# A change to a kernel

A Trainium2 kernel in raw Bass. Each change is traced through the code before it is run; then its result is given, and at the end why.

## The inputs

The reference program's inputs, by name, type and shape:

~~~text
dense_ctx: float32 [2048, 16]
ids: int32 [2048, 32]
tbl_0: float32 [1000, 128]
tbl_1: float32 [12500, 128]
tbl_2: float32 [1000, 128]
tbl_3: float32 [1000, 128]
tbl_4: float32 [1250, 128]
tbl_5: float32 [12500, 128]
tbl_6: float32 [125000, 128]
tbl_7: float32 [1000, 128]
tbl_8: float32 [1250, 128]
tbl_9: float32 [12500, 128]
tbl_10: float32 [1000, 128]
tbl_11: float32 [1000, 128]
tbl_12: float32 [1250, 128]
tbl_13: float32 [1000, 128]
tbl_14: float32 [12500, 128]
tbl_15: float32 [12500, 128]
tbl_16: float32 [1000, 128]
tbl_17: float32 [1000, 128]
tbl_18: float32 [12500, 128]
tbl_19: float32 [1000, 128]
tbl_20: float32 [1000, 128]
tbl_21: float32 [1000, 128]
tbl_22: float32 [1000, 128]
tbl_23: float32 [1000, 128]
tbl_24: float32 [1000, 128]
tbl_25: float32 [12500, 128]
tbl_26: float32 [12500, 128]
tbl_27: float32 [12500, 128]
tbl_28: float32 [1000, 128]
tbl_29: float32 [1000, 128]
tbl_30: float32 [1000, 128]
tbl_31: float32 [1000, 128]
W_top1: float32 [512, 512]
b_top1: float32 [512]
W_top2: float32 [512, 256]
b_top2: float32 [256]
W_top3: float32 [256, 1]
~~~

## The kernel

This version passes the check below.

~~~python
from contextlib import ExitStack
import concourse.bass as bass
from concourse import mybir
F32 = mybir.dt.float32
F32R = mybir.dt.float32r
I32 = mybir.dt.int32
ALU = mybir.AluOpType
ACT = mybir.ActivationFunctionType
P = 128
N_FEAT = 32
N_DENSE = 16
HALF = N_FEAT // 2
N_SEL = 12
SEL_ROWS = 1000
SEL_K = 8
SEL_P = SEL_ROWS // SEL_K
SEL_P16 = SEL_P // 16 * 16
K_HALF = SEL_K // 2
N_GATH = N_FEAT - N_SEL
CHUNK = 4
CHUNKS = [(c, min(CHUNK, N_GATH - c)) for c in range(0, N_GATH, CHUNK)]
NC = len(CHUNKS)
PAIR = 2 * P
Q = P // 4
UNITS = N_SEL // 2
UNIT_SLOTS = 2
HALF_SLOTS = 3
RAW_SLOTS = 4
def feature_slots(shapes):
    small = [f for f in range(N_FEAT) if shapes[f][0] == SEL_ROWS]
    selected = small[:N_SEL]
    return selected, [f for f in range(N_FEAT) if f not in selected]
def weight_rows(slots):
    def pair(a, b):
        i, j = sorted((slots[a], slots[b]))
        return i * N_FEAT - i * (i + 1) // 2 + j - i - 1
    n_pairs = N_FEAT * (N_FEAT - 1) // 2
    rows = []
    for g in range(HALF):
        for f in range(N_FEAT):
            h = f - HALF
            if f < HALF:
                rows.append(pair(f, g + HALF))
            elif h < g:
                rows.append(pair(f, g + HALF))
            elif h > g:
                rows.append(pair(g, h))
            else:
                rows.append(n_pairs + g)
    return rows
def dlrm_tower(nc, dense, ids, ids_selected, tables_selected, tables_gathered,
               w1, b1, w2, b2, w3, identity, row_numbers, upper_mask, out):
    n_samples = ids.shape[0]
    n_tiles = n_samples // P
    n_pairs = n_tiles // 2
    last = n_pairs - 1
    h1_n, h2_n = w2.shape
    K1, K2, K3 = w1.shape[0] // P, h1_n // P, h2_n // P
    assert n_pairs >= 3 and (K1, K2, K3) == (4, 4, 2) and NC == 5 and UNITS == 6 and n_pairs >= 4
    with ExitStack() as ctx:
        def sb(name, shape, dt=F32):
            return ctx.enter_context(nc.sbuf_tensor(name, shape, dt))
        def psum(name, shape, dt=F32):
            return ctx.enter_context(nc.psum_tensor(name, shape, dt))
        def sem(name):
            return ctx.enter_context(nc.semaphore(name))
        rows_T = sb("rows_T", [P, 2, P, N_FEAT])
        table_hi = sb("table_hi", [P, N_SEL, SEL_K, P], F32R)
        table_lo = sb("table_lo", [P, N_SEL, SEL_K, P], F32R)
        gathered = sb("gathered", [P, 2, N_GATH, P])
        onehot = sb("onehot", [P, HALF_SLOTS, K_HALF, 2, PAIR], F32R)
        id_rows = sb("id_rows", [P, UNIT_SLOTS, 2, PAIR], I32)
        tile_ids = sb("tile_ids", [P, n_tiles, N_GATH], I32)
        dense_sb = sb("dense_sb", [P, n_tiles, N_DENSE])
        ident = sb("ident", [P, P])
        row_no = sb("row_no", [P, SEL_K])
        mask = sb("mask", [P, HALF, HALF], I32)
        pairs = sb("pairs", [P, 2, N_FEAT, N_FEAT])
        w1_sb = sb("w1_sb", [P, K1, h1_n])
        w2_sb = sb("w2_sb", [P, K2, h2_n])
        vectors = sb("vectors", [P, K2 + 2 * K3])
        b1_sb, b2_sb, w3_sb = vectors[:, 0:K2], vectors[:, K2:K2 + K3], vectors[:, K2 + K3:]
        x0 = sb("x0", [P, K1, PAIR])
        x1 = sb("x1", [P, K2, PAIR])
        x2 = x0[:, 0:K3, :]
        y_sb = x1[:, 0, 0:2 * Q].rearrange("p (t s) -> p t s", t=2)
        raw_slots = [pairs[:, 0, :, :].rearrange("p g f -> p (g f)"),
                     pairs[:, 1, :, :].rearrange("p g f -> p (g f)"),
                     x0[:, :, :].rearrange("p k s -> p (k s)"),
                     x1[:, :, :].rearrange("p k s -> p (k s)")]
        def raw(f):
            return raw_slots[f % RAW_SLOTS]
        sel_ps = psum("sel_ps", [P, 2, 2, PAIR])
        gram_ps = psum("gram_ps", [P, 4 * 16 * N_FEAT])
        work_ps = psum("work_ps", [P, 2, CHUNK, P])
        chunk_bank = [0, 1, 1, 0, 0, 1, 0, 1, 0, 1]
        pairs_bank = [0, 1]
        def layer_ps(bank, n):
            return work_ps[:, bank, 2 * n:2 * n + 2, :].rearrange("p a s -> p (a s)")
        def doubles():
            return gram_ps[:, :].rearrange("p (s a g) -> p s a g", a=2, g=N_FEAT)
        def singles():
            return gram_ps[:, 0:P * N_FEAT // 4].rearrange("p (s g) -> p s g", g=N_FEAT)
        row_no_in = sem("row_no_in")
        ident_in = sem("ident_in")
        consts_in = sem("consts_in")
        weights_in = sem("weights_in")
        table_in = [sem(f"table_in{f}") for f in range(N_SEL)]
        id_row_in = [sem(f"id_row_in{s}") for s in range(UNIT_SLOTS)]
        first_ids_in = sem("first_ids_in")
        tile_ids_in = sem("tile_ids_in")
        chunk_in = [[sem(f"chunk_in{b}_{c}") for c in range(NC)] for b in range(2)]
        hi_ready = sem("hi_ready")
        table_ready = sem("table_ready")
        onehot_ready = sem("onehot_ready")
        onehot_used = sem("onehot_used")
        sel_moved = sem("sel_moved")
        chunk_turned = sem("chunk_turned")
        chunk_moved = sem("chunk_moved")
        gram_done = sem("gram_done")
        gram_read = sem("gram_read")
        pairs_merged = sem("pairs_merged")
        pairs_ready = sem("pairs_ready")
        x0_done = sem("x0_done")
        x0_ready = sem("x0_ready")
        x1_done = sem("x1_done")
        x1_ready = sem("x1_ready")
        x2_done = sem("x2_done")
        x2_ready = sem("x2_ready")
        y_done = sem("y_done")
        y_ready = sem("y_ready")
        out_stored = sem("out_stored")
        def at(i, o, per_pair, more=0):
            return i * per_pair + (o * per_pair + more)
        def out_rows(first):
            return out[:, bass.ds(first, PAIR)].rearrange("o (t q s) -> (o q) t s", t=2, q=4)
        def known_first(i, o):
            return isinstance(i, int) and i + o == 0
        block = ctx.enter_context(nc.Block())
        @block.sync
        def _(sp):
            def load_id_rows(i, o, u):
                slot = u % UNIT_SLOTS
                if u >= UNIT_SLOTS:
                    sp.wait_ge(onehot_ready, at(i, o, 2 * UNITS, 2 * (u - UNIT_SLOTS + 1)))
                elif not known_first(i, o):
                    sp.wait_ge(onehot_ready, at(i, o - 1, 2 * UNITS, 2 * (u + UNITS - UNIT_SLOTS + 1)))
                rows = ids_selected[2 * u:2 * u + 2, bass.ds(at(i, o, PAIR), PAIR)]
                sp.dma_start(id_rows[:, slot, :, :], rows.unsqueeze(0).broadcast_to([P, 2, PAIR])
                             ).then_inc(id_row_in[slot], 16)
            def load_table(f):
                if f >= RAW_SLOTS:
                    sp.wait_ge(table_ready, f - RAW_SLOTS + 1)
                sp.dma_start(raw(f)[0:SEL_P16, :], tables_selected[f, 0:SEL_P16, :]).then_inc(table_in[f], 16)
                sp.dma_start(raw(f)[SEL_P16:SEL_P, :], tables_selected[f, SEL_P16:SEL_P, :]
                             ).then_inc(table_in[f], 16)
            sp.dma_start(row_no[:, :], row_numbers).then_inc(row_no_in, 16)
            load_id_rows(0, 0, 0)
            load_table(0)
            load_table(1)
            load_id_rows(0, 0, 1)
            load_table(2)
            sp.dma_start(ident[:, :], identity).then_inc(ident_in, 16)
            load_table(3)
            for u in range(2, UNITS):
                load_table(2 * u)
                load_id_rows(0, 0, u)
                load_table(2 * u + 1)
            sp.dma_start(mask[:, :, :], upper_mask).then_inc(consts_in, 16)
            for q in range(4):
                sp.dma_start(dense_sb[32 * q:32 * q + 32, :, :],
                             dense.rearrange("(t s q) k -> q s t k", s=P // 4, q=4)[q]).then_inc(consts_in, 16)
            for src, dst in ((w1.rearrange("(k p) n -> p k n", p=P), w1_sb[:, :, :]),
                             (w2.rearrange("(k p) n -> p k n", p=P), w2_sb[:, :, :]),
                             (w3, w3_sb[:, :]), (b1, b1_sb[:, :]), (b2, b2_sb[:, :])):
                sp.dma_start(dst, src).then_inc(weights_in, 16)
            with sp.Fori(0, n_pairs - 1) as i:
                for u in range(UNITS):
                    load_id_rows(i, 1, u)
            sp.wait_ge(out_stored, n_pairs * 16)
        @block.gpsimd
        def _(pool):
            for p in range(n_pairs):
                for t in range(2):
                    if p == 0 and t == 0:
                        pool.wait_ge(first_ids_in, 16)
                    elif p == 0:
                        pool.wait_ge(tile_ids_in, 16)
                    for c, (first, n) in enumerate(CHUNKS):
                        if p > 0:
                            pool.wait_ge(chunk_turned, 2 * NC * (p - 1) + NC * t + c + 1)
                        pool.nop(nofuse=True)
                        for g in range(first, first + n):
                            slot_id = tile_ids[:, 2 * p + t, g:g + 1]
                            nc.gpsimd.indirect_dma_start(
                                gathered[:, t, g, :], None, tables_gathered[g],
                                bass.IndirectOffsetOnAxis(ap=slot_id, axis=0)).then_inc(chunk_in[t][c], 16)
        @block.tensor
        def _(pe):
            def turn(i, o, cc, bank=None):
                t, c = divmod(cc, NC)
                first, n = CHUNKS[c]
                pe.wait_ge(chunk_in[t][c], at(i, o, 16 * n, 16 * n))
                first_pair = known_first(i, o)
                if bank is not None:
                    pe.wait_ge(chunk_moved, at(i, o, 2 * NC, cc))
                elif cc == 1 and not first_pair:
                    pe.wait_ge(sel_moved, at(i, o, UNITS, 2))
                elif cc in (3, 5) and not first_pair:
                    pe.wait_ge(x0_ready, at(i, o - 1, 2, 1 if cc == 3 else 2))
                elif cc in (6, 7) and not first_pair:
                    pe.wait_ge(x1_ready, at(i, o - 1, 2, cc - 5))
                elif cc >= 2:
                    earlier = max(b for b in range(cc) if chunk_bank[b] == chunk_bank[cc])
                    pe.wait_ge(chunk_moved, at(i, o, 2 * NC, earlier + 1))
                for g in range(n):
                    last_op = nc.tensor.transpose(work_ps[:, chunk_bank[cc] if bank is None else bank, g, :], gathered[:, t, first + g, :],
                                                  ident[:, :])
                last_op.then_inc(chunk_turned, 1)
            def select(i, o, u):
                for h in range(2):
                    pe.wait_ge(onehot_ready, at(i, o, 2 * UNITS, 2 * u + h + 1))
                    if h == 0 and u >= 2:
                        pe.wait_ge(sel_moved, at(i, o, UNITS, u - 1))
                    elif h == 0 and not known_first(i, o):
                        pe.wait_ge(sel_moved, at(i, o - 1, UNITS, UNITS + u - 1))
                    for e in range(2):
                        for kk in range(K_HALF):
                            k = h * K_HALF + kk
                            for part in (table_hi, table_lo):
                                last_op = nc.tensor.matmul(sel_ps[:, u % 2, e, :], part[0:SEL_P, 2 * u + e, k, :],
                                                           onehot[0:SEL_P, (2 * u + h) % HALF_SLOTS, kk, e, :],
                                                           start=(e == 0 and k == 0 and part is table_hi),
                                                           stop=(e == 1 and k == SEL_K - 1 and part is table_lo))
                    last_op.then_inc(onehot_used, 1)
            def gram_waits(i, o, t):
                pe.wait_ge(chunk_moved, at(i, o, 2 * NC, NC * (t + 1)))
                pe.wait_ge(sel_moved, at(i, o, UNITS, UNITS))
                if not (known_first(i, o) and t == 0):
                    pe.wait_ge(gram_read, at(i, o, 2, t))
            def gram_doubles(t):
                for s in range(P // 4):
                    for j in range(2):
                        rows = rows_T[:, t, 4 * s + 2 * j:4 * s + 2 * j + 2, :].rearrange("p a g -> p (a g)")
                        last_op = nc.tensor.matmul(gram_ps[64 * j:64 * j + 64, 64 * s:64 * s + 64], rows, rows,
                                                   start=True, stop=True)
                last_op.then_inc(gram_done, 1)
            def gram_singles(t):
                for s in range(P // 4):
                    for j in range(4):
                        rows = rows_T[:, t, 4 * s + j, :]
                        last_op = nc.tensor.matmul(singles()[32 * j:32 * j + 32, s, :], rows, rows,
                                                   start=True, stop=True)
                last_op.then_inc(gram_done, 1)
            def turn_pairs(i, o, t, bank):
                pe.wait_ge(pairs_ready, at(i, o, 2, t + 1))
                for k in range(K1):
                    g = HALF + k * (P // N_FEAT)
                    last_op = nc.tensor.transpose(
                        work_ps[:, bank, k, :],
                        pairs[:, t, g:g + P // N_FEAT, :].rearrange("p g f -> p (g f)"), ident[:, :])
                last_op.then_inc(x0_done, 1)
            def layer3(i, o, bank=1):
                pe.wait_ge(x2_ready, at(i, o, 1, 1))
                for k in range(K3):
                    samples = x2[:, k, :].rearrange("p (t q s) -> p q t s", t=2, q=4)
                    for q in range(4):
                        last_op = nc.tensor.matmul(
                            work_ps[32 * q:32 * q + 32, bank, 0, 0:2 * Q].rearrange("p (t s) -> p t s", t=2),
                            w3_sb[:, k:k + 1].to_broadcast([P, 32]), samples[:, q, :, :],
                            start=(k == 0), stop=(k == K3 - 1))
                last_op.then_inc(y_done, 1)
            def layer1(i, o, m):
                for n in range(2):
                    for k in range(K1):
                        first = (2 * m + n) * P
                        last_op = nc.tensor.matmul(layer_ps(m, n), w1_sb[:, k, first:first + P],
                                                   x0[:, k, :], start=(k == 0), stop=(k == K1 - 1))
                last_op.then_inc(x1_done, 1)
            def layer2(i, o):
                pe.wait_ge(x1_ready, at(i, o, 2, 2))
                for n in range(K3):
                    for k in range(K2):
                        last_op = nc.tensor.matmul(layer_ps(0, n), w2_sb[:, k, n * P:(n + 1) * P],
                                                   x1[:, k, :], start=(k == 0), stop=(k == K2 - 1))
                last_op.then_inc(x2_done, 1)
            def to_first_gram(i, o):
                turn(i, o, 0)
                select(i, o, 2)
                turn(i, o, 1)
                pe.wait_ge(chunk_moved, at(i, o, 2 * NC, 1))
                turn_pairs(i, o - 1, 0, pairs_bank[0])
                select(i, o, 3)
                turn(i, o, 2)
                turn(i, o, 3)
                select(i, o, 4)
                pe.wait_ge(chunk_moved, at(i, o, 2 * NC, 3))
                turn_pairs(i, o - 1, 1, pairs_bank[1])
                turn(i, o, 4)
                select(i, o, 5)
                turn(i, o, 5)
                for m in range(2):
                    pe.wait_ge(chunk_moved, at(i, o, 2 * NC, 5 + m))
                    layer1(i, o - 1, m)
                gram_waits(i, o, 0)
                gram_doubles(0)
                turn(i, o, 6)
                turn(i, o, 7)
            for u in range(UNITS):
                pe.wait_ge(table_ready, 2 * u + 2)
                select(0, 0, u)
                if u == 1:
                    pe.wait_ge(ident_in, 16)
                for cc in ((), (0,), (1, 2), (3, 4), (5,), (6, 7))[u]:
                    turn(0, 0, cc)
            gram_waits(0, 0, 0)
            gram_doubles(0)
            select(0, 1, 0)
            turn(0, 0, 8)
            turn(0, 0, 9)
            select(0, 1, 1)
            gram_waits(0, 0, 1)
            gram_singles(1)
            pe.wait_ge(weights_in, 80)
            with pe.Fori(0, n_pairs - 2) as i:
                to_first_gram(i, 1)
                select(i, 2, 0)
                turn(i, 1, 8)
                turn(i, 1, 9)
                select(i, 2, 1)
                pe.wait_ge(chunk_moved, at(i, 1, 2 * NC, 9))
                layer2(i, 0)
                gram_waits(i, 1, 1)
                gram_singles(1)
                layer3(i, 0)
            def layer1_tile(t):
                pe.wait_ge(x0_ready, 2 * last + t + 1)
                for n in range(K2):
                    for k in range(K1):
                        last_op = nc.tensor.matmul(work_ps[:, 1 - t, n, :], w1_sb[:, k, n * P:(n + 1) * P],
                                                   x0[:, k, t * P:(t + 1) * P],
                                                   start=(k == 0), stop=(k == K1 - 1))
                last_op.then_inc(x1_done, 1)
            def layer2_tile(t):
                pe.wait_ge(x1_ready, 2 * last + t + 1)
                for n in range(K3):
                    for k in range(K2):
                        last_op = nc.tensor.matmul(work_ps[:, 1 - t, n, :], w2_sb[:, k, n * P:(n + 1) * P],
                                                   x1[:, k, t * P:(t + 1) * P],
                                                   start=(k == 0), stop=(k == K2 - 1))
                last_op.then_inc(x2_done, 1)
            def layer3_tile(t):
                pe.wait_ge(x2_ready, last + t + 1)
                for k in range(K3):
                    for q in range(4):
                        first = t * P + q * Q
                        last_op = nc.tensor.matmul(work_ps[32 * q:32 * q + 32, 1 - t, K3, 0:Q],
                                                   w3_sb[:, k:k + 1].to_broadcast([P, 32]),
                                                   x2[:, k, first:first + Q],
                                                   start=(k == 0), stop=(k == K3 - 1))
                last_op.then_inc(y_done, 1)
            to_first_gram(0, last)
            pe.wait_ge(chunk_moved, 2 * NC * last + 7)
            layer2(0, last - 1)
            turn(0, last, 8, 1)
            layer3(0, last - 1, 0)
            turn(0, last, 9, 1)
            pe.wait_ge(y_ready, last)
            turn_pairs(0, last, 0, 0)
            gram_waits(0, last, 1)
            gram_singles(1)
            layer1_tile(0)
            turn_pairs(0, last, 1, 0)
            layer1_tile(1)
            layer2_tile(0)
            layer2_tile(1)
            layer3_tile(0)
            layer3_tile(1)
        @block.scalar
        def _(act):
            def move_chunk(i, o, cc, bank=None):
                t, c = divmod(cc, NC)
                first, n = CHUNKS[c]
                act.wait_ge(chunk_turned, at(i, o, 2 * NC, cc + 1))
                nc.scalar.activation(
                    rows_T[:, t, :, N_SEL + first:N_SEL + first + n],
                    work_ps[:, chunk_bank[cc] if bank is None else bank, 0:n, :].rearrange("p f s -> p s f"), ACT.Copy).then_inc(chunk_moved, 1)
            def move_unit(i, o, u):
                if u == 0 and not known_first(i, o):
                    act.wait_ge(gram_done, at(i, o, 2))
                act.wait_ge(onehot_used, at(i, o, 2 * UNITS, 2 * u + 2))
                nc.scalar.activation(rows_T[:, :, :, 2 * u:2 * u + 2].rearrange("p t s e -> p (t s) e"),
                                     sel_ps[:, u % 2, :, :].rearrange("p e s -> p s e"), ACT.Copy
                                     ).then_inc(sel_moved, 1)
            def move_x0(i, o, t, bank):
                act.wait_ge(x0_done, at(i, o, 2, t + 1))
                nc.scalar.activation(
                    x0[:, :, t * P:(t + 1) * P].rearrange("p k (s q) -> p k q s", q=4),
                    work_ps[:, bank, :, :].rearrange("p k (q s) -> p k q s", q=4), ACT.Copy).then_inc(x0_ready, 1)
            def move_x1(i, o, m):
                act.wait_ge(x1_done, at(i, o, 2, m + 1))
                if m == 0 and not known_first(i, o):
                    act.wait_ge(out_stored, at(i, o, 16))
                for n in range(2 * m, 2 * m + 2):
                    last_op = nc.scalar.activation(x1[:, n, :], layer_ps(m, n % 2), ACT.Relu,
                                                   bias=b1_sb[:, n:n + 1])
                last_op.then_inc(x1_ready, 1)
            def move_x2(i, o):
                act.wait_ge(x2_done, at(i, o, 1, 1))
                for n in range(K3):
                    last_op = nc.scalar.activation(x2[:, n, :], layer_ps(0, n), ACT.Relu,
                                                   bias=b2_sb[:, n:n + 1])
                last_op.then_inc(x2_ready, 1)
            def move_y(i, o, bank=1):
                act.wait_ge(y_done, at(i, o, 1, 1))
                nc.scalar.activation(y_sb, work_ps[:, bank, 0, 0:2 * Q].rearrange("p (t s) -> p t s", t=2),
                                     ACT.Copy).then_inc(y_ready, 1)
                act.wait_ge(y_ready, at(i, o, 1, 1))
                act.dma_start(out_rows(at(i, o, PAIR)), y_sb[0:P:32, :, :]).then_inc(out_stored, 16)
            def to_first_gram(i, o):
                move_chunk(i, o, 0)
                move_unit(i, o, 2)
                move_chunk(i, o, 1)
                move_x0(i, o - 1, 0, pairs_bank[0])
                move_unit(i, o, 3)
                move_chunk(i, o, 2)
                move_chunk(i, o, 3)
                move_unit(i, o, 4)
                move_x0(i, o - 1, 1, pairs_bank[1])
                move_chunk(i, o, 4)
                move_unit(i, o, 5)
                move_chunk(i, o, 5)
                move_x1(i, o - 1, 0)
                move_x1(i, o - 1, 1)
            def step_and_next(i, o):
                to_first_gram(i, o)
                for cc in range(6, 2 * NC):
                    move_chunk(i, o, cc)
                move_x2(i, o - 1)
                move_unit(i, o + 1, 0)
                move_y(i, o - 1)
                move_unit(i, o + 1, 1)
            act.dma_start(tile_ids[:, 0, :], ids[0:P, :]).then_inc(first_ids_in, 16)
            act.dma_start(tile_ids[:, 1:, :], ids[P:, :].rearrange("(t p) g -> p t g", p=P)
                          ).then_inc(tile_ids_in, 16)
            def split_table(f):
                act.wait_ge(table_in[f], 32)
                nc.scalar.activation(table_hi[0:SEL_P, f, :, :].rearrange("p k d -> p (k d)"),
                                     raw(f)[0:SEL_P, :], ACT.Copy).then_inc(hi_ready, 1)
            split_table(0)
            split_table(1)
            for u in range(UNITS):
                if u + 1 < UNITS:
                    split_table(2 * u + 2)
                    split_table(2 * u + 3)
                move_unit(0, 0, u)
                for cc in ((), (0,), (1, 2), (3, 4), (5,), (6, 7))[u]:
                    move_chunk(0, 0, cc)
            move_chunk(0, 0, 8)
            move_chunk(0, 0, 9)
            move_unit(0, 1, 0)
            move_unit(0, 1, 1)
            act.wait_ge(weights_in, 80)
            step_and_next(0, 1)
            with act.Fori(0, n_pairs - 3) as i:
                step_and_next(i, 2)
            to_first_gram(0, last)
            move_chunk(0, last, 6)
            move_chunk(0, last, 7)
            move_x2(0, last - 1)
            move_chunk(0, last, 8, 1)
            move_y(0, last - 1, 0)
            move_chunk(0, last, 9, 1)
            def move_x1_tile(t):
                act.wait_ge(x1_done, 2 * last + t + 1)
                if t == 0:
                    act.wait_ge(out_stored, 16 * last)
                for n in range(K2):
                    last_op = nc.scalar.activation(x1[:, n, t * P:(t + 1) * P], work_ps[:, 1 - t, n, :],
                                                   ACT.Relu, bias=b1_sb[:, n:n + 1])
                last_op.then_inc(x1_ready, 1)
            def move_x2_tile(t):
                act.wait_ge(x2_done, last + t + 1)
                for n in range(K3):
                    last_op = nc.scalar.activation(x2[:, n, t * P:(t + 1) * P], work_ps[:, 1 - t, n, :],
                                                   ACT.Relu, bias=b2_sb[:, n:n + 1])
                last_op.then_inc(x2_ready, 1)
            def move_y_tile(t):
                act.wait_ge(y_done, last + t + 1)
                nc.scalar.activation(y_sb[:, t, :], work_ps[:, 1 - t, K3, 0:Q], ACT.Copy).then_inc(y_ready, 1)
            move_x0(0, last, 0, 0)
            move_x0(0, last, 1, 0)
            move_x1_tile(0)
            move_x1_tile(1)
            move_x2_tile(0)
            move_x2_tile(1)
            move_y_tile(0)
            move_y_tile(1)
            act.wait_ge(y_ready, last + 2)
            act.dma_start(out_rows(last * PAIR), y_sb[0:P:32, :, :]).then_inc(out_stored, 16)
        @block.vector
        def _(dve):
            def compare(i, o, u, halves=(0, 1)):
                slot = u % UNIT_SLOTS
                dve.wait_ge(id_row_in[slot], at(i, o, 16 * UNITS // UNIT_SLOTS, 16 * (u // UNIT_SLOTS + 1)))
                for h in halves:
                    if not (known_first(i, o) and 2 * u + h < HALF_SLOTS):
                        dve.wait_ge(onehot_used, at(i, o, 2 * UNITS, 2 * u + h - HALF_SLOTS + 1))
                    for kk in range(K_HALF):
                        k = h * K_HALF + kk
                        for e in range(2):
                            last_op = nc.vector.tensor_scalar(onehot[:, (2 * u + h) % HALF_SLOTS, kk, e, :],
                                                              id_rows[:, slot, e, :], row_no[:, k:k + 1], None,
                                                              ALU.is_equal)
                    last_op.then_inc(onehot_ready, 1)
            def turn_doubles(i, o, q):
                if q == 0:
                    dve.wait_ge(gram_done, at(i, o, 2, 1))
                quadrant = slice(32 * q, 32 * q + 32)
                last_op = nc.vector.transpose(pairs[quadrant, 0, :, :],
                                              doubles()[quadrant, :, q % 2, :].rearrange("p s g -> p g s"))
                if q == 3:
                    last_op.then_inc(gram_read, 1)
            def turn_singles(i, o):
                dve.wait_ge(gram_done, at(i, o, 2, 2))
                nc.vector.transpose(pairs[:, 1, :, :], singles().rearrange("p s g -> p g s")
                                    ).then_inc(gram_read, 1)
            def merge_pairs(i, o, t):
                dve.wait_ge(gram_read, at(i, o, 2, t + 1))
                dve.nop(nofuse=True)
                nc.vector.copy_predicated(pairs[:, t, HALF:, HALF:], mask[:, :, :], pairs[:, t, 0:HALF, 0:HALF]
                                          ).then_inc(pairs_merged, 1)
                dve.wait_ge(pairs_merged, at(i, o, 2, t + 1))
                diagonal = pairs[:, t, HALF:, :].rearrange("p g f -> p (g f)")[:, HALF::N_FEAT + 1]
                nc.vector.tensor_copy(diagonal, dense_sb[:, bass.ds(at(i, o, 2, t), 1), :].rearrange(
                    "p t k -> p (t k)")).then_inc(pairs_ready, 1)
            def split_table(f):
                dve.wait_ge(hi_ready, f + 1)
                nc.vector.tensor_tensor(table_lo[0:SEL_P, f, :, :].rearrange("p k d -> p (k d)"),
                                        raw(f)[0:SEL_P, :],
                                        table_hi[0:SEL_P, f, :, :].rearrange("p k d -> p (k d)").bitcast(F32),
                                        ALU.subtract).then_inc(table_ready, 1)
            def to_first_gram(i, o):
                turn_singles(i, o - 1)
                compare(i, o, 3, (1,))
                merge_pairs(i, o - 1, 1)
                compare(i, o, 4)
                compare(i, o, 5)
            def gram0_and_next(i, o):
                compare(i, o + 1, 0)
                compare(i, o + 1, 1, (0,))
                for q in range(4):
                    turn_doubles(i, o, q)
                compare(i, o + 1, 1, (1,))
                merge_pairs(i, o, 0)
                compare(i, o + 1, 2)
                compare(i, o + 1, 3, (0,))
            dve.wait_ge(row_no_in, 16)
            compare(0, 0, 0)
            split_table(0)
            split_table(1)
            compare(0, 0, 1, (0,))
            split_table(2)
            compare(0, 0, 1, (1,))
            split_table(3)
            for u in range(2, UNITS):
                compare(0, 0, u, (0,))
                split_table(2 * u)
                split_table(2 * u + 1)
                compare(0, 0, u, (1,))
            dve.wait_ge(consts_in, 80)
            gram0_and_next(0, 0)
            with dve.Fori(0, n_pairs - 2) as i:
                to_first_gram(i, 1)
                gram0_and_next(i, 1)
            to_first_gram(0, last)
            for q in range(4):
                turn_doubles(0, last, q)
            merge_pairs(0, last, 0)
            turn_singles(0, last)
            merge_pairs(0, last, 1)
def kernel(**inputs):
    import numpy as np
    import concourse.bacc as bacc
    from concourse.bass_utils import run_bass_kernel_spmd
    tables = [np.asarray(inputs[f"tbl_{f}"]) for f in range(N_FEAT)]
    selected, gathered = feature_slots([t.shape for t in tables])
    ids = np.asarray(inputs["ids"])
    arrays = {
        "dense": np.asarray(inputs["dense_ctx"]),
        "ids": ids[:, gathered],
        "ids_selected": ids[:, selected].T,
        "tables_selected": np.stack([tables[f].reshape(SEL_P, SEL_K * P) for f in selected]),
        **{f"table_{f}": tables[f] for f in gathered},
        "w1": np.asarray(inputs["W_top1"])[weight_rows(selected + gathered)],
        "b1": np.asarray(inputs["b_top1"]).reshape(-1, P).T,
        "w2": np.asarray(inputs["W_top2"]),
        "b2": np.asarray(inputs["b_top2"]).reshape(-1, P).T,
        "w3": np.asarray(inputs["W_top3"]).reshape(-1, P).T,
        "identity": np.eye(P, dtype=np.float32),
        "row_numbers": np.arange(P * SEL_K, dtype=np.float32).reshape(P, SEL_K),
        "upper_mask": np.tile(np.triu(np.ones((HALF, HALF), np.int32), 1), (P, 1, 1)),
    }
    arrays = {name: np.ascontiguousarray(a) for name, a in arrays.items()}
    nc = bacc.Bacc("TRN2", target_bir_lowering=False, num_devices=1)
    dram = {name: nc.dram_tensor(name, a.shape, mybir.dt.from_np(a.dtype), kind="ExternalInput").ap()
            for name, a in arrays.items()}
    n_samples = ids.shape[0]
    out = nc.dram_tensor("out", (1, n_samples), F32, kind="ExternalOutput").ap()
    dlrm_tower(nc, dram["dense"], dram["ids"], dram["ids_selected"], dram["tables_selected"],
               [dram[f"table_{f}"] for f in gathered], dram["w1"], dram["b1"], dram["w2"], dram["b2"],
               dram["w3"], dram["identity"], dram["row_numbers"], dram["upper_mask"], out)
    result = run_bass_kernel_spmd(nc, [arrays], core_ids=[0])
    return result.results[0]["out"].reshape(n_samples, 1)
~~~

## The check

Each version is built for the chip and then run in the instruction-level simulator with its race detector on. The run must end, and the outputs must be finite and agree with the reference within bounds. A version can fail by a data race, a semaphore race, a deadlock, NaN or inf, wrong values, a read of memory that it has not written, or a refusal by the build. The simulator fills memory that was never written with NaN and refuses most reads of bytes that still belong to an earlier tile. The race detector takes semaphore waits and drains, with what follows from them, as order. Queue order serves between TensorE's matmuls and transposes, except in the row-tile case below; on another engine it does not order a compute instruction's write after an earlier compute instruction's read, whatever the distance. It also counts as data races, when nothing orders them, two engines on one PSUM bank and 32-partition quadrant, reads included; two matmuls from different row tiles of one tiling mode into one bank and quadrant; and two Pool instructions in which different Q7 cores both read or both write the same 16 partitions, the cores being counted from each operand's start partition. A wait on an engine's compute instruction covers its earlier compute instructions. Most reads of SBUF or PSUM bytes last written under another tensor's name are refused, padding included.

## Change 1, to the kernel above

~~~diff
--- before.py
+++ after.py
@@ -26,6 +26,7 @@
 UNIT_SLOTS = 2
 HALF_SLOTS = 3
 RAW_SLOTS = 4
+SPLIT_K = 2
 def feature_slots(shapes):
     small = [f for f in range(N_FEAT) if shapes[f][0] == SEL_ROWS]
     selected = small[:N_SEL]
@@ -97,6 +98,9 @@
         pairs_bank = [0, 1]
         def layer_ps(bank, n):
             return work_ps[:, bank, 2 * n:2 * n + 2, :].rearrange("p a s -> p (a s)")
+        end_ps = gram_ps[:, 2 * 512:3 * 512].rearrange("p (n s) -> p n s", s=P)
+        def tile_ps(t, n, halves=2):
+            return end_ps[:, n - halves, :] if t == 1 and n >= halves else work_ps[:, 1 - t, n, :]
         def doubles():
             return gram_ps[:, :].rearrange("p (s a g) -> p s a g", a=2, g=N_FEAT)
         def singles():
@@ -130,6 +134,9 @@
         y_done = sem("y_done")
         y_ready = sem("y_ready")
         out_stored = sem("out_stored")
+        x0_half_ready = sem("x0_half_ready")
+        x1_half_ready = sem("x1_half_ready")
+        x2_half_ready = sem("x2_half_ready")
         def at(i, o, per_pair, more=0):
             return i * per_pair + (o * per_pair + more)
         def out_rows(first):
@@ -170,13 +177,17 @@
             for q in range(4):
                 sp.dma_start(dense_sb[32 * q:32 * q + 32, :, :],
                              dense.rearrange("(t s q) k -> q s t k", s=P // 4, q=4)[q]).then_inc(consts_in, 16)
+            load_id_rows(0, 1, 0)
+            load_id_rows(0, 1, 1)
             for src, dst in ((w1.rearrange("(k p) n -> p k n", p=P), w1_sb[:, :, :]),
                              (w2.rearrange("(k p) n -> p k n", p=P), w2_sb[:, :, :]),
                              (w3, w3_sb[:, :]), (b1, b1_sb[:, :]), (b2, b2_sb[:, :])):
                 sp.dma_start(dst, src).then_inc(weights_in, 16)
-            with sp.Fori(0, n_pairs - 1) as i:
+            for u in range(2, UNITS):
+                load_id_rows(0, 1, u)
+            with sp.Fori(0, n_pairs - 2) as i:
                 for u in range(UNITS):
-                    load_id_rows(i, 1, u)
+                    load_id_rows(i, 2, u)
             sp.wait_ge(out_stored, n_pairs * 16)
         @block.gpsimd
         def _(pool):
@@ -333,24 +344,37 @@
                 gram_waits(i, 1, 1)
                 gram_singles(1)
                 layer3(i, 0)
+            def turn_last_pairs():
+                pe.wait_ge(pairs_ready, 2 * last + 2)
+                for k in range(K1):
+                    g = HALF + k * (P // N_FEAT)
+                    last_op = nc.tensor.transpose(
+                        tile_ps(1, k), pairs[:, 1, g:g + P // N_FEAT, :].rearrange("p g f -> p (g f)"), ident[:, :])
+                last_op.then_inc(x0_done, 1)
             def layer1_tile(t):
                 pe.wait_ge(x0_ready, 2 * last + t + 1)
+                if t == 1:
+                    pe.wait_ge(x0_half_ready, 1)
                 for n in range(K2):
                     for k in range(K1):
-                        last_op = nc.tensor.matmul(work_ps[:, 1 - t, n, :], w1_sb[:, k, n * P:(n + 1) * P],
+                        last_op = nc.tensor.matmul(tile_ps(t, n), w1_sb[:, k, n * P:(n + 1) * P],
                                                    x0[:, k, t * P:(t + 1) * P],
                                                    start=(k == 0), stop=(k == K1 - 1))
                 last_op.then_inc(x1_done, 1)
             def layer2_tile(t):
                 pe.wait_ge(x1_ready, 2 * last + t + 1)
+                if t == 1:
+                    pe.wait_ge(x1_half_ready, 1)
                 for n in range(K3):
                     for k in range(K2):
-                        last_op = nc.tensor.matmul(work_ps[:, 1 - t, n, :], w2_sb[:, k, n * P:(n + 1) * P],
+                        last_op = nc.tensor.matmul(tile_ps(t, n, 1), w2_sb[:, k, n * P:(n + 1) * P],
                                                    x1[:, k, t * P:(t + 1) * P],
                                                    start=(k == 0), stop=(k == K2 - 1))
                 last_op.then_inc(x2_done, 1)
             def layer3_tile(t):
                 pe.wait_ge(x2_ready, last + t + 1)
+                if t == 1:
+                    pe.wait_ge(x2_half_ready, 1)
                 for k in range(K3):
                     for q in range(4):
                         first = t * P + q * Q
@@ -370,7 +394,7 @@
             gram_waits(0, last, 1)
             gram_singles(1)
             layer1_tile(0)
-            turn_pairs(0, last, 1, 0)
+            turn_last_pairs()
             layer1_tile(1)
             layer2_tile(0)
             layer2_tile(1)
@@ -471,17 +495,23 @@
             move_chunk(0, last, 8, 1)
             move_y(0, last - 1, 0)
             move_chunk(0, last, 9, 1)
+            def move_x0_half():
+                act.wait_ge(x0_done, 2 * last + 2)
+                nc.scalar.activation(
+                    x0[:, 0:K1 // 2, P:].rearrange("p k (s q) -> p k q s", q=4),
+                    work_ps[:, 0, 0:K1 // 2, :].rearrange("p k (q s) -> p k q s", q=4), ACT.Copy
+                    ).then_inc(x0_ready, 1)
             def move_x1_tile(t):
                 act.wait_ge(x1_done, 2 * last + t + 1)
                 if t == 0:
                     act.wait_ge(out_stored, 16 * last)
-                for n in range(K2):
+                for n in range(K2 if t == 0 else K2 // 2):
                     last_op = nc.scalar.activation(x1[:, n, t * P:(t + 1) * P], work_ps[:, 1 - t, n, :],
                                                    ACT.Relu, bias=b1_sb[:, n:n + 1])
                 last_op.then_inc(x1_ready, 1)
             def move_x2_tile(t):
                 act.wait_ge(x2_done, last + t + 1)
-                for n in range(K3):
+                for n in range(K3 if t == 0 else K3 // 2):
                     last_op = nc.scalar.activation(x2[:, n, t * P:(t + 1) * P], work_ps[:, 1 - t, n, :],
                                                    ACT.Relu, bias=b2_sb[:, n:n + 1])
                 last_op.then_inc(x2_ready, 1)
@@ -489,7 +519,7 @@
                 act.wait_ge(y_done, last + t + 1)
                 nc.scalar.activation(y_sb[:, t, :], work_ps[:, 1 - t, K3, 0:Q], ACT.Copy).then_inc(y_ready, 1)
             move_x0(0, last, 0, 0)
-            move_x0(0, last, 1, 0)
+            move_x0_half()
             move_x1_tile(0)
             move_x1_tile(1)
             move_x2_tile(0)
@@ -536,10 +566,14 @@
                     "p t k -> p (t k)")).then_inc(pairs_ready, 1)
             def split_table(f):
                 dve.wait_ge(hi_ready, f + 1)
-                nc.vector.tensor_tensor(table_lo[0:SEL_P, f, :, :].rearrange("p k d -> p (k d)"),
-                                        raw(f)[0:SEL_P, :],
-                                        table_hi[0:SEL_P, f, :, :].rearrange("p k d -> p (k d)").bitcast(F32),
-                                        ALU.subtract).then_inc(table_ready, 1)
+                raw_f = raw(f).rearrange("p (k d) -> p k d", d=P)
+                for k in range(0, SEL_K, SPLIT_K):
+                    last_op = nc.vector.tensor_tensor(
+                        table_lo[0:SEL_P, f, k:k + SPLIT_K, :].rearrange("p k d -> p (k d)"),
+                        raw_f[0:SEL_P, k:k + SPLIT_K, :].rearrange("p k d -> p (k d)"),
+                        table_hi[0:SEL_P, f, k:k + SPLIT_K, :].rearrange("p k d -> p (k d)").bitcast(F32),
+                        ALU.subtract)
+                last_op.then_inc(table_ready, 1)
             def to_first_gram(i, o):
                 turn_singles(i, o - 1)
                 compare(i, o, 3, (1,))
@@ -550,8 +584,11 @@
                 compare(i, o + 1, 0)
                 compare(i, o + 1, 1, (0,))
                 for q in range(4):
+                    if q == 2 and known_first(i, o):
+                        compare(i, o + 1, 1, (1,))
                     turn_doubles(i, o, q)
-                compare(i, o + 1, 1, (1,))
+                if not known_first(i, o):
+                    compare(i, o + 1, 1, (1,))
                 merge_pairs(i, o, 0)
                 compare(i, o + 1, 2)
                 compare(i, o + 1, 3, (0,))
@@ -579,6 +616,20 @@
             merge_pairs(0, last, 0)
             turn_singles(0, last)
             merge_pairs(0, last, 1)
+            dve.wait_ge(x0_done, 2 * last + 2)
+            nc.vector.tensor_copy(x0[:, K1 // 2:, P:].rearrange("p k (s q) -> p k q s", q=4),
+                                  end_ps[:, 0:K1 // 2, :].rearrange("p k (q s) -> p k q s", q=4)
+                                  ).then_inc(x0_half_ready, 1)
+            dve.wait_ge(x1_done, 2 * last + 2)
+            for n in range(K2 // 2, K2):
+                last_op = nc.vector.tensor_scalar(x1[:, n, P:], tile_ps(1, n), b1_sb[:, n:n + 1], 0.0,
+                                                  ALU.add, ALU.max)
+            last_op.then_inc(x1_half_ready, 1)
+            dve.wait_ge(x2_done, last + 2)
+            for n in range(K3 // 2, K3):
+                last_op = nc.vector.tensor_scalar(x2[:, n, P:], tile_ps(1, n, 1), b2_sb[:, n:n + 1], 0.0,
+                                                  ALU.add, ALU.max)
+            last_op.then_inc(x2_half_ready, 1)
 def kernel(**inputs):
     import numpy as np
     import concourse.bacc as bacc
~~~

### Trace

1. The hunks, in order.
- `SPLIT_K = 2`: new constant.
- `end_ps` = `gram_ps[:, 1024:1536]` as [128, 4, 128]; `tile_ps(t, n, halves)` returns `end_ps[:, n - halves, :]` for t = 1 and n ≥ halves, else `work_ps[:, 1 - t, n, :]`.
- Three new semaphores: `x0_half_ready`, `x1_half_ready`, `x2_half_ready`.
- Sync: `load_id_rows(0, 1, 0)` and `(0, 1, 1)` move ahead of the weight DMAs; units 2 to 5 of pair 1 are unrolled; the loop runs `n_pairs - 2` trips at offset 2.
- PE: `turn_last_pairs` replaces `turn_pairs(0, last, 1, 0)`; the tile layers use `tile_ps` and wait on the half semaphores for t = 1.
- ACT: `move_x0_half`; `move_x1_tile(1)` and `move_x2_tile(1)` cover half of n.
- DVE: `split_table` in four pieces; `compare(0, 1, 1, (1,))` moves between `turn_doubles` q = 1 and q = 2 on the first pair; three tail steps read `end_ps` and write `x0`, `x1`, `x2`.

2. PSUM layout. `sel_ps` holds 1024 fp32 (2 banks), `gram_ps` 2048 (4 banks), `work_ps` 1024 (2 banks): 8 banks, unchanged. `end_ps` is gram bank 2 exactly. `singles()` covers columns 0 to 1023, gram banks 0 and 1; `doubles()` covers all four. `end_ps` is a view of `gram_ps`, so the name is the same.

3. Sync counts. Pair 1 gets units 0 to 5 once; the loop with i = 0 to n_pairs − 3 loads pairs 2 to n_pairs − 1. Each slot still gets 3 × 16 = 48 per pair, matching `16 * UNITS // UNIT_SLOTS`. `load_id_rows(0, 1, 0)`: i + o = 1, so it waits `onehot_ready` ≥ 2·(0 + 4 + 1) = 10; unit 1 waits 12. Do these waits now ahead of the weights deadlock? Counts 10 and 12 come from `compare(0, 0, 4)` and `compare(0, 0, 5)`, which need tables, `onehot_used` and id rows issued earlier; `weights_in` is waited for by PE and ACT only after pair 0. `load_id_rows(0, 1, 2)` comes after the weights and waits 14, from `compare(0, 1, 0)`, which needs `onehot_used` ≥ 11 of pair 0. No cycle forms.

4. `split_table` on DVE. `raw(f)` is [128, 1024], viewed as k = 8, d = 128. Pieces k = 0, 2, 4, 6 write disjoint parts of `table_lo` and read nothing another piece writes. `table_ready` rises on the last piece, and the check says a wait on an instruction covers its earlier ones, so the reload of the raw slot in `load_table` stays ordered. Both SBUF inputs start at partition 0.

5. The moved compare. `compare(0, 1, 1, (1,))` waits `onehot_used` ≥ 12 + 3 − 3 + 1 = 13, given by `select(0, 1, 0)` h = 0. On PE that follows `gram_doubles(0)` and waits `onehot_ready` ≥ 13 (from `compare(0, 1, 0)`, earlier on DVE) and `sel_moved` ≥ 5. It needs no `gram_read`; the first PE wait on `gram_read` ≥ 1 is `gram_waits(0, 0, 1)`, later. So DVE gets 13 and goes on to q = 2 and 3. The order of `onehot_ready` increments is unchanged: 13, 14, 15, 16. In the loop i is a register, `known_first` is false, and the old position holds. The `onehot` slot (2·1 + 1) % 3 = 0 was last read by `select(0, 1, 0)` h = 0, which is exactly count 13.

6. `turn_last_pairs`. k = 0, 1 go to work bank 0, k = 2, 3 to gram bank 2. Is gram bank 2 still being read? Its last readers are `turn_doubles(0, last, q)`, whose `gram_read` 2·last + 1 PE waited for in `gram_waits(0, last, 1)`. Work bank 0 was read by `move_x0(0, last, 0, 0)`; `layer1_tile(0)` waited `x0_ready` ≥ 2·last + 1. `pairs_ready` ≥ 2·last + 2 equals the old `at(0, last, 2, 2)`, and it also covers `turn_singles(0, last)`, which reads banks 0 and 1 only.

7. The x0 half on DVE. It waits `x0_done` ≥ 2·last + 2, reads `end_ps[:, 0:2]`, written by k = 2, 3, and writes `x0[:, 2:4, 128:]`. ACT meanwhile reads work bank 0 and writes `x0[:, 0:2, 128:]`: different banks, disjoint bytes. Earlier readers of `x0[:, 2:4, 128:]` are `layer1` matmuls on PE, ahead of the waited transposes; the earlier ACT writer `move_x0(last − 1, 1)` is covered through PE's wait on `x0_ready`. One PSUM input, fp32 SBUF output: legal.

8. `layer1_tile(1)`. It waits `x0_ready` ≥ 2·last + 2 (ACT done with work bank 0) and `x0_half_ready` ≥ 1 (DVE done with gram bank 2). n = 0, 1 write bank 0, n = 2, 3 write `end_ps` 0, 1. Each group runs k = 0 to 3 with `start=(k == 0)` before the next starts. The Trainium skill, page PSUM — Partial Sum Buffer, states that a first matmul clears bits, not data, so finished group n = 2 survives group n = 3.

9. The x1 half. DVE waits `x1_done` ≥ 2·last + 2 and writes `x1[:, 2:4, 128:]` as max(x + b1, 0), the same as Relu with bias. Was `b1_sb` loaded for DVE? DVE has no `weights_in` wait, but PE waited `weights_in` ≥ 80 before the instruction that raises `x1_done`, so the order follows. Does it clash with the output DMA? `y_sb` is `x1[:, 0, 0:64]`, disjoint. Earlier readers, `layer2(0, last − 1)`, are on PE before the wait. The scalar in SBUF and the input in PSUM both start at partition 0.

10. `layer2_tile`. t = 0 writes work bank 1 after `x1_ready` 2·last + 1 and reads only `x1[:, k, 0:128]`, away from DVE's bytes. t = 1 with halves = 1: n = 0 writes work bank 0 slot 0, n = 1 writes `end_ps[:, 0]`. `x1_ready` ≥ 2·last + 2 covers ACT's reads of bank 0, and `x1_half_ready` covers DVE's reads of bank 2.

11. The x2 half. DVE waits `x2_done` ≥ last + 2: pairs 0 to last − 1 give last, the two tiles give last + 2. It reads `tile_ps(1, 1, 1)` = `end_ps[:, 0]` and writes `x2[:, 1, 128:]` = `x0[:, 1, 128:]`. That region was written by `move_x0_half` and read by `layer1_tile(1)`; the write is covered through PE's `x0_ready` wait, the read by being earlier on PE than the waited instruction. ACT writes `x0[:, 0, 128:]` from bank 0. `layer3_tile(0)` writes bank 1 and reads columns 0 to 127. `layer3_tile(1)` waits both `x2_ready` ≥ last + 2 and `x2_half_ready`, then writes bank 0 slot 2.

12. Semaphores. Each half semaphore has one increment and one wait at 1. `x0_ready`, `x1_ready`, `x2_ready` keep their counts, each from ACT alone. The new DVE waits depend on PE work that needs no later DVE step.

13. Weighing. No fault was found. The riskiest new access is PE rewriting gram bank 2 while DVE may read it; `pe.wait_ge(x0_half_ready, 1)` and `pe.wait_ge(x1_half_ready, 1)` close it, and `gram_waits(0, last, 1)` closes the first write. The version should pass.

Verdict before the run: it passes the check (chance of passing: 88 in 100).

### Result

The version passed the check. It also gave the right result on a Trainium2 chip.

## Why change 1 passed

A near version failed with a data race:

~~~text
PsumBankConflict: PSUM bank conflict (core 0): Activation READ(work_ps) and the earlier DVE READ(work_ps) both use PSUM bank 6, partitions 0-31, and nothing orders them: the earlier instruction is DVE instruction #889 and engine Activation is only synchronized with DVE instructions through #888.
Prior Instruction I-3791 : DVE TensorCopy wait:S[x0_done]>=16 out=[dt.float32@x0_set+640:[[1024, 128], [256, 2], [1, 4], [4, 32]]] in=[dt.float32@work_ps_set+256:[[1024, 128], [1, 256]]]  update:S[x0_half_ready]++1
[cut]
~~~

From that version to this one:

~~~diff
--- before.py
+++ after.py
@@ -99,4 +99,7 @@
         def layer_ps(bank, n):
             return work_ps[:, bank, 2 * n:2 * n + 2, :].rearrange("p a s -> p (a s)")
+        end_ps = gram_ps[:, 2 * 512:3 * 512].rearrange("p (n s) -> p n s", s=P)
+        def tile_ps(t, n, halves=2):
+            return end_ps[:, n - halves, :] if t == 1 and n >= halves else work_ps[:, 1 - t, n, :]
         def doubles():
             return gram_ps[:, :].rearrange("p (s a g) -> p s a g", a=2, g=N_FEAT)
@@ -342,4 +345,11 @@
                 gram_singles(1)
                 layer3(i, 0)
+            def turn_last_pairs():
+                pe.wait_ge(pairs_ready, 2 * last + 2)
+                for k in range(K1):
+                    g = HALF + k * (P // N_FEAT)
+                    last_op = nc.tensor.transpose(
+                        tile_ps(1, k), pairs[:, 1, g:g + P // N_FEAT, :].rearrange("p g f -> p (g f)"), ident[:, :])
+                last_op.then_inc(x0_done, 1)
             def layer1_tile(t):
                 pe.wait_ge(x0_ready, 2 * last + t + 1)
@@ -348,5 +358,5 @@
                 for n in range(K2):
                     for k in range(K1):
-                        last_op = nc.tensor.matmul(work_ps[:, 1 - t, n, :], w1_sb[:, k, n * P:(n + 1) * P],
+                        last_op = nc.tensor.matmul(tile_ps(t, n), w1_sb[:, k, n * P:(n + 1) * P],
                                                    x0[:, k, t * P:(t + 1) * P],
                                                    start=(k == 0), stop=(k == K1 - 1))
@@ -358,5 +368,5 @@
                 for n in range(K3):
                     for k in range(K2):
-                        last_op = nc.tensor.matmul(work_ps[:, 1 - t, n, :], w2_sb[:, k, n * P:(n + 1) * P],
+                        last_op = nc.tensor.matmul(tile_ps(t, n, 1), w2_sb[:, k, n * P:(n + 1) * P],
                                                    x1[:, k, t * P:(t + 1) * P],
                                                    start=(k == 0), stop=(k == K2 - 1))
@@ -385,5 +395,5 @@
             gram_singles(1)
             layer1_tile(0)
-            turn_pairs(0, last, 1, 0)
+            turn_last_pairs()
             layer1_tile(1)
             layer2_tile(0)
@@ -609,14 +619,14 @@
             dve.wait_ge(x0_done, 2 * last + 2)
             nc.vector.tensor_copy(x0[:, K1 // 2:, P:].rearrange("p k (s q) -> p k q s", q=4),
-                                  work_ps[:, 0, K1 // 2:, :].rearrange("p k (q s) -> p k q s", q=4)
+                                  end_ps[:, 0:K1 // 2, :].rearrange("p k (q s) -> p k q s", q=4)
                                   ).then_inc(x0_half_ready, 1)
             dve.wait_ge(x1_done, 2 * last + 2)
             for n in range(K2 // 2, K2):
-                last_op = nc.vector.tensor_scalar(x1[:, n, P:], work_ps[:, 0, n, :], b1_sb[:, n:n + 1], 0.0,
+                last_op = nc.vector.tensor_scalar(x1[:, n, P:], tile_ps(1, n), b1_sb[:, n:n + 1], 0.0,
                                                   ALU.add, ALU.max)
             last_op.then_inc(x1_half_ready, 1)
             dve.wait_ge(x2_done, last + 2)
             for n in range(K3 // 2, K3):
-                last_op = nc.vector.tensor_scalar(x2[:, n, P:], work_ps[:, 0, n, :], b2_sb[:, n:n + 1], 0.0,
+                last_op = nc.vector.tensor_scalar(x2[:, n, P:], tile_ps(1, n, 1), b2_sb[:, n:n + 1], 0.0,
                                                   ALU.add, ALU.max)
             last_op.then_inc(x2_half_ready, 1)
~~~

The tail splits the x0, x1 and x2 evacuations of tile 1 between ACT and DVE, and both halves start on one count, for x0 `act.wait_ge(x0_done, 2 * last + 2)` and `dve.wait_ge(x0_done, 2 * last + 2)`. Nothing orders them against each other. The deciding rule is in the check and the message: two engines on one PSUM bank and quadrant race, reads included. The Trainium skill, page PSUM — Partial Sum Buffer, agrees: a ScalarE read with a VectorE read collides even on disjoint columns.

In the near version DVE read `work_ps[:, 0, K1 // 2:, :]`. That is the message's `work_ps_set+256` (slot 2 × 128), written to `x0_set+640` (2 × 256 + 128). The ACT read is cut off; it is likely `move_x0_half`, reading slots 0 and 1 of the same bank.

Here `tile_ps` sends the upper half to `end_ps`, columns 1024 to 1535 of `gram_ps`, a bank ACT never reads. `turn_last_pairs` writes k = 2, 3 there and DVE reads `end_ps[:, 0:K1 // 2, :]`. The x1 and x2 halves get the same separation; their conflict in the near version is likely, but the message does not report it. Reuse of `end_ps` is ordered by `gram_waits(0, last, 1)`, `x0_half_ready` and `x1_half_ready`.

The trace in hindsight. No step that the verdict rests on was found false. Step 1's "the tile layers use `tile_ps`" holds for `layer1_tile` and `layer2_tile` only; `layer3_tile` still writes `work_ps`. Step 7 decided it: "different banks, disjoint bytes" for the ACT and DVE reads after `x0_done`, resting on step 2's placing of `end_ps` in a whole bank of `gram_ps`. The near version failed at that DVE read, against an ACT read of the same bank. Step 13 ranked PE's rewrite of `end_ps` as riskiest instead of the concurrent reads, and step 9 did not state the bank separation for the x1 halves, though step 8's placement implies it. The result settles that the transitive orders in steps 7, 9 and 11 satisfy the detector and that the DVE `tensor_scalar` from PSUM builds. No step rested on left-out lines.

To carry over. When a PSUM evacuation is split between ACT and DVE behind the same semaphore count, check that the two halves lie in different banks (or quadrants), since disjoint columns of one bank still collide. Then check that each rewrite of the borrowed bank waits for its last reader.
